# A change to a kernel

A Trainium2 kernel in raw Bass. Each change is traced through the code before it is run; then its result is given, and at the end why.

## The inputs

The reference program's inputs, by name, type and shape:

~~~text
x: float32 [8, 128, 256]
ctx_2048: float32 [8, 128, 256]
mask_BxS2_bk0: bool [8, 128]
g_xattn: float32 [4]
g_ffn: float32 [4]
L0_xattn_time_decay: float32 [256]
L0_xattn_time_first: float32 [256]
L0_ffn_Wr: float32 [8, 256]
L0_ffn_Wg: float32 [8, 176, 256]
L0_ffn_Wu: float32 [8, 176, 256]
L0_ffn_Wd: float32 [8, 256, 176]
L0_ffn_Wsg: float32 [352, 256]
L0_ffn_Wsu: float32 [352, 256]
L0_ffn_Wsd: float32 [256, 352]
L1_ffn_norm_w: float32 [256]
L1_ffn_gate_w: float32 [32, 256]
L1_ffn_w13: float32 [32, 256, 256]
L1_ffn_w2: float32 [32, 128, 256]
L1_ffn_shared_gate_w: float32 [256, 128]
L1_ffn_shared_up_w: float32 [256, 128]
L1_ffn_shared_down_w: float32 [128, 256]
L2_xattn_Wq: float32 [256, 256]
L2_xattn_Wk: float32 [256, 256]
L2_xattn_Wv: float32 [256, 256]
L2_ffn_Wg: float32 [8, 256, 256]
L2_ffn_Wu: float32 [8, 256, 256]
L2_ffn_Wd: float32 [8, 256, 256]
L2_ffn_Ga: float32 [2, 256, 64]
L2_ffn_Gb: float32 [2, 64, 256]
L2_ffn_Ua: float32 [2, 256, 64]
L2_ffn_Ub: float32 [2, 64, 256]
L2_ffn_Da: float32 [2, 256, 64]
L2_ffn_Db: float32 [2, 64, 256]
L2_ffn_Wr: float32 [256, 8]
L2_ffn_temperature: float32 [1]
L3_xattn_wq: float32 [256, 256]
L3_xattn_bq: float32 [256]
L3_xattn_wkv: float32 [512, 256]
L3_xattn_bkv: float32 [512]
L3_xattn_wp: float32 [256, 256]
L3_xattn_bp: float32 [256]
L3_ffn_router_w: float32 [8, 256]
L3_ffn_gate_w: float32 [8, 512, 256]
L3_ffn_up_w: float32 [8, 512, 256]
L3_ffn_down_w: float32 [8, 256, 512]
~~~

## The kernel

This version passes the check below. Parts that the changes do not touch are left out, as marked.

~~~python
from contextlib import ExitStack
import numpy as np
import concourse.bass as bass
from concourse import mybir
from concourse.alu_op_type import AluOpType as ALU
STAGES = 8
F32 = mybir.dt.float32
F16 = mybir.dt.float16
BF16 = mybir.dt.bfloat16
U8 = mybir.dt.uint8
ACT = mybir.ActivationFunctionType
AX = mybir.AxisListType
P = 128
B, S, D = 8, 128, 256
T = B * S
KD = D // P
HALF = T // 2
# ... lines 18 to 22 left out
E1, F1 = 32, 128
# ... lines 24 to 29 left out
NT = (NT0, NT1, NT2, NT3)
EXPERTS = (E0, E1, E2, E3)
ROUTER_AT = (0, E0, E0 + E1, E0 + E1 + E2)
# ... lines 33 to 38 stand in the diff
GOLDEN_LOWER = float(0.5 - np.log(4.0 / 3.0))
# ... lines 40 to 43 left out
ROUND = 1.5 * 2.0 ** 23
def build(nc, a, out):
    with ExitStack() as ctx:
        def sb(name, shape, dt=F32):
            return ctx.enter_context(nc.sbuf_tensor(name, shape, dt))
        sems = {}
        def sem(name, k=None):
            key = name if k is None else f"{name}_{k}"
            if key not in sems:
                sems[key] = ctx.enter_context(nc.semaphore(key))
            return sems[key]
        ps = ctx.enter_context(nc.psum_tensor("ps", [P, 8, 512], F32))
        x = sb("x", [P, B, D])
# ... lines 57 to 62 stand in the diff
        ident = sb("ident", [P, P])
        ident16 = sb("ident16", [P, P], F16)
# ... lines 65 to 71 stand in the diff
        veps = sb("veps", [P, B])
        rstd = sb("rstd", [P, B])
        rms = sb("rms", [P, B])
# ... lines 75 to 80 stand in the diff
        wdec = sb("wdec", [P, KD])
        tinv = sb("tinv", [P, 1])
        mask8 = sb("mask8", [P, B, S], U8)
        k2T = sb("k2T", [P, B, H2 // 4, S], F16)
# ... lines 85 to 105 left out
            def take(self, shape, dt=F32, rows=P):
                n = 1
                for k in shape:
                    n *= k
                words = n if dt == F32 else (n + 1) // 2
                v = arena[0:rows, self.at:self.at + words]
                self.at += words
                assert self.at <= ARENA, self.at
                if dt != F32:
                    v = v.bitcast(dt)
                if len(shape) > 1:
                    names = "abcdef"[:len(shape)]
                    v = v.rearrange(f"p ({' '.join(names)}) -> p {' '.join(names)}",
                                    **{c: k for c, k in zip(names[1:], shape[1:])})
                return v
# ... lines 121 to 123 left out
        ar = Arena()
        LW = B * SEG
# ... lines 126 to 128 left out
        wk_bb = ar.take([LW + 1])
# ... lines 130 to 136 stand in the diff
        wq_f = wb[:, 0, :].rearrange("p (w o d) -> p w o d", w=2, o=KD)
        wq_i = wb[:, 1, 0:HALF].bitcast(BF16).rearrange("p (w o d) -> p w o d", w=2, o=KD)
        wq_diag = wb[:, 1, HALF:T].rearrange("p (k o) -> p k o", k=4)
        ar = Arena()
        a1_mask = ar.take([B, S])
        a1_neg = ar.take([B, S])
        a1_p = ar.take([B, S])
        a1_pT = ar.take([B, S])
        a1_s = ar.take([6, B])
# ... lines 146 to 152 stand in the diff
        f_wT = ar.take([T], rows=E1)
# ... lines 154 to 162 left out
        m_sel = ar.take([B, E1])
        m_last = ar.take([B, E1])
        m_raw = ar.take([T], rows=E1)
        m_selT = ar.take([T], rows=E1)
        m_cum = ar.take([T], rows=E1)
# ... lines 168 to 176 stand in the diff
        ar = Arena()
        a2_q = ar.take([B, H2, DH2])
        a2_st = ar.take([B, H2, 4, DH2], F16)
        a2_qT = ar.take([2, H2 // 4, S], F16)
# ... lines 181 to 184 left out
        ar = Arena()
# ... lines 186 to 197 left out
        def bank(k):
            return ps[:, k, :]
# ... lines 200 to 205 stand in the diff
            return 2 * tiles(L)
        def slot_tiles(L, slot):
            return sum((NT[m] + 1 - slot) // 2 for m in range(L))
        def wb_loads(L, slot):
            return slot_tiles(L, slot) + (slot_tiles(1, slot) if L else 0)
        def at(n, j, per=2):
            return n if j is None else per * j + n
        def turns_before(s):
            return s if s < 7 else 6
        @block.sync
        def _(sp):
# ... lines 217 to 221 left out
            sp.dma_start(normw[:, :], a["norm_w"]).then_inc(sem("small_in"), 16)
# ... lines 223 to 227 left out
            for k in range(LORA_T):
                if k:
                    sp.wait_ge(sem("folded_out"), 16 * k)
                if k % (F2 // P) == 0:
                    if k:
                        sp.wait_ge(sem("fold_mm"), k)
                    sp.dma_start(lora[:, :, :], a["lora"][:, k * P // F2]).then_inc(sem("lora_in"), 16)
# ... lines 235 to 238 left out
            sp.dma_start(wr[:, :, :], a["wr"]).then_inc(sem("late_in"), 16)
            sp.dma_start(wq2[:, :, :], a["wq2"]).then_inc(sem("late_in"), 16)
            sp.dma_start(bq3[:, :], a["bq3"].partition_broadcast(P)).then_inc(sem("late_in"), 16)
            sp.dma_start(bp3[:, :], a["bp3"].partition_broadcast(P)).then_inc(sem("late_in"), 16)
            sp.dma_start(mask8[:, :, :].rearrange("p b s -> p (b s)"),
                         a["mask"].rearrange("b s -> (b s)").partition_broadcast(P)).then_inc(sem("late_in"), 16)
            sp.wait_ge(sem("ones"), 1)
            for L in range(2):
                sp.dma_start(routed[L][EXPERTS[L]].rearrange("(p k) -> p k", p=P), ones[:, 0:T // P]).then_inc(sem("ones_out"), 16)
            sp.wait_ge(sem("ones_out"), 16 * 2)
# ... lines 249 to 257 stand in the diff
                    sp.wait_ge(sem("wT_ready", 1), 1)
                else:
                    sp.wait_ge(sem("wT_half"), (2, None, 4, 6)[L])
# ... lines 261 to 267 stand in the diff
                sp.dma_start(wb[:, slot, :], routed[L][row].partition_broadcast(P))\
# ... lines 269 to 280 stand in the diff
                    if i >= 2:
                        w_load(a["w0"][i], i % 2, i - 1)
                        sp.wait_ge(sem("sw_done"), 2 * i - 2)
                    for lo, hi, row in PIECES[i]:
# ... lines 285 to 299 left out
            def loads_3():
                per = F3 // P
# ... lines 302 to 314 left out
            sp.wait_ge(sem("late_in"), 16 * 5)
        @block.gpsimd
        def _(pool):
            steps = [0]
            def link(ins):
                steps[0] += 1
                ins.then_inc(sem("pool_step"), 1)
                pool.wait_ge(sem("pool_step"), steps[0])
# ... lines 323 to 358 left out
            def whole_weights():
# ... lines 360 to 367 left out
                for k in range(4):
                    ins = nc.gpsimd.tensor_scalar(wq_diag[:, k, :], ident[:, :], wq_s[:, 1, k:k + 1], None, ALU.mult)
                ins.then_inc(sem("wq_diag"), 1)
            def keys_2():
                for b in range(B):
# ... lines 373 to 388 left out
                    ins = nc.gpsimd.tensor_tensor(k_st[:, sl, :, 3, :], raw, k_st[:, sl, :, 2, :], ALU.subtract)
                    ins.then_inc(sem("k2_split"), 1)
                    pool.wait_ge(sem("k2_split"), b + 1)
            def sw(L, k, half, j=None):
                loads = 32 if L == 0 else 16
                arrived = 16 * wb_loads(L, k % 2) + loads * (k // 2 + 1)
                n = halves(L) + 2 * k + half + 1
                pool.wait_ge(sem("silu_done"), at(n, j, 4))
# ... lines 397 to 403 stand in the diff
                for k in range(2):
                    for half in range(2):
                        sw(L, k, half)
                with pool.Fori(0, TURNS[L]) as j:
# ... lines 408 to 421 left out
            if STAGES > 2:
                pool.wait_ge(sem("late_in"), 16 * 5)
# ... lines 424 to 449 left out
        def _(act):
            act.wait_ge(sem("small_in"), 16 * 5)
            nc.scalar.activation(tg[:, :], gates[:, :], ACT.Tanh).then_inc(sem("tg"), 1)
            nc.scalar.activation(wdec[:, :], td[:, :], ACT.Exp).then_inc(sem("decay"), 1)
            def turned(s, dst, scale=None):
                for half in range(2):
                    act.wait_ge(sem("turn"), 2 * turns_before(s) + half + 1)
                    for c in range(KD):
                        src = bank(2 * c + half)
                        o = dst(c, half)
                        if len(o.shape) == 3:
# ... lines 461 to 466 stand in the diff
                return lambda c, half: t[:, c, half * (B // 2):(half + 1) * (B // 2), 1:SEG]
            act.wait_ge(sem("wkv_edges"), 5)
            for half in range(2):
                act.wait_ge(sem("ctxT_turn"), half + 1)
                for c in range(KD):
                    nc.scalar.activation(seg_of(ctxT)(c, half), bank(4 + 2 * c + half).rearrange("p (b s) -> p b s", b=B // 2),
                                         ACT.Copy).then_inc(sem("ctxT_ready"), 1)
# ... lines 474 to 479 left out
            for k in range(LORA_T):
# ... lines 481 to 483 left out
                nc.scalar.activation(fold_add[:, 0:2 * D], bank(4), ACT.Copy).then_inc(sem("fold_add"), 1)
                nc.scalar.activation(fold_add[:, 2 * D:3 * D], ps[:, 5, 0:D], ACT.Copy).then_inc(sem("fold_add"), 1)
# ... lines 486 to 491 left out
            for b in range(B):
# ... lines 493 to 496 left out
                nc.scalar.activation(k_raw[:, sl, :], ps[:, 6, 0:D], ACT.Copy).then_inc(sem("k2_raw"), 1)
# ... lines 498 to 508 left out
                nc.scalar.activation(k3T[:, b, :, :].rearrange("p g s -> p (g s)"), bank(4), ACT.Copy).then_inc(sem("k3_ready"), 1)
# ... lines 510 to 516 left out
            nc.scalar.activation(wscale[:, :, :].rearrange("p a b -> p (a b)"), bank(5), ACT.Copy).then_inc(sem("wi"), 1)
# ... lines 518 to 521 left out
            def wT_copy(L):
                n = EXPERTS[L]
                act.wait_ge(sem("w_turn"), L + 1)
                dst = m_raw if L == 1 else f_wT
                for h in range(2):
                    nc.scalar.activation(dst[0:n, h * HALF:(h + 1) * HALF], ps[0:n, 5 + h, :], ACT.Copy)\
                        .then_inc(sem("wT_out" if L == 1 else "wT_half"), 1)
            def silu(L, k, half, j=None):
                n = halves(L) + 2 * k + half + 1
# ... lines 531 to 576 stand in the diff
                turned(2, xT_of)
# ... lines 578 to 580 left out
                for h in range(2):
# ... lines 582 to 588 stand in the diff
                nc.scalar.activation(m_r, ps[0:E1, 0, 0:D], ACT.Copy).then_inc(sem("r_out"), 1)
            if STAGES > 4:
                turned(4, xT_of)
# ... lines 592 to 595 left out
                for b in range(B):
                    act.wait_ge(sem("q2_norm"), b + 1)
                    nc.scalar.activation(a2_st[:, b, :, 1, :], a2_q[:, b, :, :], ACT.Copy).then_inc(sem("q2_hi_act"), 1)
                for n in range(4 * B):
# ... lines 600 to 603 left out
                    nc.scalar.activation(a2_p[:, n % 2, :, :, :].rearrange("p j g s -> p (j g s)"),
# ... lines 605 to 611 stand in the diff
                                     scale=tinv[:, 0:1]).then_inc(sem("golden_tanh"), 1)
                act.wait_ge(sem("golden_dist"), 1)
                nc.scalar.activation(f_w[:, :, 0:E2], f_a, ACT.Exp, scale=-1.0 / 0.1).then_inc(sem("golden_exp"), 1)
                nc.scalar.activation(f_b, f_a, ACT.Exp, scale=-1.0 / 0.3).then_inc(sem("golden_exp"), 1)
                ffn(2)
            if STAGES > 6:
# ... lines 618 to 628 left out
                for b in range(B):
# ... lines 630 to 634 left out
                    for h in range(2):
# ... lines 636 to 638 left out
                        nc.scalar.activation(a3_pT[:, 8 * h:8 * h + 8, :].rearrange("p h s -> p (h s)"),
# ... lines 640 to 646 stand in the diff
        def _(pe):
            def turn(s, src=xn):
                for t in range(B):
                    pe.wait_ge(sem("xn_ready"), B * s + t + 1)
                    for c in range(KD):
                        last = nc.tensor.transpose(ps[:, 2 * c + t // 4, (t % 4) * S:(t % 4 + 1) * S],
# ... lines 653 to 667 stand in the diff
                pe.wait_ge(sem("w_ready"), L + 1)
                for t in range(B):
                    last = nc.tensor.transpose(ps[0:n, 5 + t // 4, (t % 4) * S:(t % 4 + 1) * S],
                                               f_w[:, t, 0:n], ident[:, :])
                if L == 1:
                    for t in range(B):
                        last = nc.tensor.transpose(ps[0:n, (7, 4)[t // 4], (t % 4) * S:(t % 4 + 1) * S],
                                                   m_sel[:, t, :], ident[:, :])
# ... lines 676 to 717 stand in the diff
                gate_up(L, 0, 1)
                turn_w(L)
                if L == 1:
# ... lines 721 to 723 left out
                    last.then_inc(sem("last_turn"), 1)
                    pe.wait_ge(sem("last_out"), 1)
# ... lines 726 to 729 left out
                    last.then_inc(sem("xs_mm"), 1)
# ... lines 731 to 740 left out
                with pe.Fori(0, TURNS[L]) as j:
                    pair(2, j)
                    pair(3, j)
                if NT[L] % 2:
# ... lines 745 to 751 stand in the diff
                    pe.wait_ge(sem("r_out"), 1)
                    for t in range(B):
                        nc.tensor.matmul(ps[:, 4 + t // 2, (t % 2) * D:(t % 2 + 1) * D], m_dropT[:, t * S:(t + 1) * S], m_r,
                                         start=False, stop=False, skip_group_check=True)
# ... lines 756 to 789 left out
            for b in range(B):
# ... lines 791 to 800 left out
                nc.tensor.matmul(bank(5), ones[0:1, :], bkv3[:, :], start=False, stop=True).then_inc(sem("kv3_mm"), 1)
# ... lines 802 to 824 left out
            for c in range(KD):
                pe.wait_ge(sem("wkv_y"), c + 1)
                if c == 0:
                    pe.wait_ge(sem("turned"), 2 * KD)
# ... lines 829 to 833 left out
            pe.wait_ge(sem("k2_ready"), B)
# ... lines 835 to 840 stand in the diff
                turn(2)
                pe.wait_ge(sem("turned"), 2 * KD * 3)
# ... lines 843 to 860 left out
            if STAGES > 4:
                turn(4)
                pe.wait_ge(sem("turned"), 2 * KD * 5)
# ... lines 864 to 979 left out
        def _(dve):
            steps = [0]
            def link(ins):
                steps[0] += 1
                ins.then_inc(sem("dve_step"), 1)
                dve.wait_ge(sem("dve_step"), steps[0])
            def layer_norm(s, signal=True):
# ... lines 987 to 989 left out
                for t in range(B):
                    ins = nc.vector.bn_aggr(mv[:, t, :], stats[:, t, :])
# ... lines 992 to 994 left out
                for t in range(B):
                    ins = nc.vector.tensor_scalar(xn[:, t, :], x[:, t, :], mv[:, t, 0:1], rstd[:, t:t + 1],
                                                  ALU.subtract, ALU.mult)
                    if signal:
                        ins.then_inc(sem("xn_ready"), 1)
# ... lines 1000 to 1003 left out
            def wkv():
# ... lines 1005 to 1007 left out
                for c in range(KD):
                    dve.wait_ge(sem("turned"), 2 * KD)
                    k = wk_k[:, c, :, :].rearrange("p b s -> p (b s)")
                    pp = wk_pp[:, 1:LW + 1]
                    before = wk_pp[:, 0:LW]
# ... lines 1013 to 1020 left out
                for c in range(KD):
# ... lines 1022 to 1030 left out
                    link(nc.vector.reciprocal(wk_d[:, 0, :], wk_d[:, 0, :]))
                    ins = nc.vector.tensor_tensor(wk_k[:, c, :, :].rearrange("p b s -> p (b s)"), wk_d[:, 0, :], wk_d[:, 1, :], ALU.mult)
# ... lines 1033 to 1041 stand in the diff
                link(ins)
# ... lines 1043 to 1052 left out
            def softmax(L):
# ... lines 1054 to 1059 left out
                nc.vector.tensor_tensor(lg, scores, spread(mx, n), ALU.subtract).then_inc(sem("router_arg"), 1)
# ... lines 1061 to 1064 left out
            def before(v):
# ... lines 1066 to 1071 left out
            def make_tri():
                link(nc.vector.memset(f_tri, 0.0))
                for e in range(1, E0):
                    ins = nc.vector.memset(f_tri[:, e, 0:e], 1.0)
                link(ins)
            def hidden(L, k, half, j=None):
# ... lines 1078 to 1087 stand in the diff
                if before:
                    e = k - 1 if j is None else 2 * j + (k - 1)
# ... lines 1090 to 1127 stand in the diff
                link(nc.vector.tensor_reduce(f_rk, f_cmp, AX.X, ALU.add))
# ... lines 1129 to 1131 left out
            if STAGES > 2:
# ... lines 1133 to 1141 left out
                nc.vector.tensor_tensor(a1_p, a1_p, spread(a1_s[:, 1, :], S), ALU.subtract).then_inc(sem("a1_arg"), 1)
# ... lines 1143 to 1147 left out
                for b in range(B):
                    ins = nc.vector.scalar_tensor_tensor(x[:, b, :], ps[:, b // 2, (b % 2) * D:(b % 2 + 1) * D],
                                                         a1_s[:, 4, b:b + 1], x[:, b, :], ALU.mult, ALU.add)
                link(ins)
            if STAGES > 3:
# ... lines 1153 to 1157 left out
                link(nc.vector.scalar_tensor_tensor(flat, xn[:, :, :].rearrange("p t d -> p (t d)"), tg[:, 5:6], flat, ALU.mult, ALU.add))
                dve.wait_ge(sem("rms"), 1)
# ... lines 1160 to 1165 stand in the diff
                nc.vector.tensor_copy(m_x[:, :, 0:E1], f_w)
                for t in range(B):
                    ins = nc.vector.max(m_top[:, t, :], f_w[:, t, :])
                link(ins)
                link(nc.vector.memset(m_top[:, :, TOP1:8], -1.0))
                for t in range(B):
                    ins = nc.vector.match_replace(m_rep[:, t, :], m_top[:, t, :], m_x[:, t, :], -2.0)
# ... lines 1173 to 1177 left out
                nc.vector.tensor_tensor(f_w, f_w, spread(f_s8[:, 4, :], E1), ALU.mult).then_inc(sem("w_ready"), 1)
                dve.wait_ge(sem("wT_out"), 4)
                link(nc.vector.tensor_tensor_scan(m_cum, m_selT, m_zero, 0.0, ALU.add, ALU.add))
                nc.vector.scalar_tensor_tensor(f_wT, m_cum, float(CAPACITY), m_raw, ALU.is_le, ALU.mult)\
                    .then_inc(sem("wT_ready", 1), 1)
                nc.vector.scalar_tensor_tensor(m_dropT, m_cum, float(CAPACITY), m_raw, ALU.is_gt, ALU.mult)\
# ... lines 1184 to 1189 stand in the diff
                groups = a2_q.rearrange("p b h d -> p (b h) d")
# ... lines 1191 to 1209 left out
                for b in range(B):
# ... lines 1211 to 1215 left out
                    ins = nc.vector.tensor_tensor(a2_o, pv[:, :, 0:DH2], a2_rc.unsqueeze(2).to_broadcast((P, H2, DH2)), ALU.mult)
                    ins.then_inc(sem("o2"), 1)
                    dve.wait_ge(sem("o2"), b + 1)
# ... lines 1219 to 1225 stand in the diff
                dve.wait_ge(sem("golden_tanh"), 1)
# ... lines 1227 to 1252 left out
            if STAGES > 6:
                def whole(src, k):
                    amax, scale, inv = (a3_s[:, k, i, :] for i in range(3))
# ... lines 1256 to 1258 left out
                    for t in range(B):
                        ins = nc.vector.tensor_scalar(a3_y[:, t, :], src[:, t, :], inv[:, t:t + 1], ROUND, ALU.mult, ALU.add)
# ... lines 1261 to 1264 left out
                def whole_out(k):
                    dve.wait_ge(sem("whole_mm", k), 1)
                    for t in range(B):
                        ins = nc.vector.scalar_tensor_tensor(a3_y[:, t, :], ps[:, t // 2, (t % 2) * D:(t % 2 + 1) * D],
# ... lines 1269 to 1281 left out
                for b in range(B):
# ... lines 1283 to 1291 left out
                    def out_3(b):
# ... lines 1293 to 1295 left out
                        for i in range(4):
                            ins = nc.vector.tensor_tensor(a3_o[:, b, :].rearrange("p (g i d) -> p i g d", i=4, d=DH3)[:, i, :, :],
                                                          pv[:, 4 * i:4 * i + 4, 0:DH3],
                                                          a3_rc[:, 4 * i:4 * i + 4].unsqueeze(2).to_broadcast((P, 4, DH3)), ALU.mult)
                        ins.then_inc(sem("o3"), 1)
# ... lines 1301 to 1307 left out
                flat = x[:, :, :].rearrange("p t d -> p (t d)")
# ... lines 1309 to 1314 stand in the diff
                link(nc.vector.tensor_tensor(f_eq, f_cmp, f_w[:, :, 0:E3].unsqueeze(2).to_broadcast((P, B, E3, E3)), ALU.mult))
# ... lines 1316 to 1325 left out
def pack_tiles(gate, up, down):
# ... lines 1327 to 1330 left out
    first = [pad(m).reshape(n, P, KD, P).transpose(0, 3, 2, 1).reshape(n, P, D) for m in (gate, up)]
# ... lines 1332 to 1359 left out
    both = np.concatenate([i["L2_xattn_Wk"], i["L2_xattn_Wv"]])
# ... lines 1361 to 1380 left out
~~~

## The check

Each version is built for the chip and then run in the instruction-level simulator with its race detector on. The run must end, and the outputs must be finite and agree with the reference within bounds. A version can fail by a data race, a semaphore race, a deadlock, NaN or inf, wrong values, a read of memory that it has not written, or a refusal by the build. The simulator fills memory that was never written with NaN and refuses most reads of bytes that still belong to an earlier tile.

## Change 1, to the kernel above

~~~diff
--- before.py
+++ after.py
@@ -33,6 +33,7 @@
 ROUTERS = E0 + E1 + E2 + E3
 TOP0, TOP1 = 2, 4
 CAPACITY = 2 * T * TOP1 // E1
+WSCALE = 64.0
 WROW = 3 * D
 LORA_E, LORA_R = 2, 64
 GOLDEN_CENTER = float(1.0 / np.e)
@@ -57,6 +58,7 @@
         xn = sb("xn", [P, B, D])
         turned_buf = sb("turned_buf", [P, KD * B * SEG])
         xT = turned_buf[:, 0:KD * T].rearrange("p (c t) -> p c t", c=KD)
+        x16 = turned_buf[:, 0:KD * T].bitcast(F16).rearrange("p (i c t) -> p i c t", i=2, c=KD)
         wk_k = turned_buf[:, :].rearrange("p (c b s) -> p c b s", c=KD, b=B)
         ctx_sb = sb("ctx_sb", [P, B, D])
         ctxT = sb("ctxT", [P, KD, B, SEG])
@@ -65,7 +67,9 @@
         identb = sb("identb", [P, P], BF16)
         gates = sb("gates", [P, 8])
         tg = sb("tg", [P, 8])
+        tg_ffn = sb("tg_ffn", [P, 8])
         wr = sb("wr", [P, KD, ROUTERS])
+        wr16 = sb("wr16", [P, 2, KD, ROUTERS], F16)
         normw = sb("normw", [P, KD])
         stats = sb("stats", [P, B, 6])
         mv = sb("mv", [P, B, 2])
@@ -75,6 +79,7 @@
         mhalf = sb("mhalf", [P, 256])
         ones = sb("ones", [P, P])
         W = sb("W", [P, 2, WROW])
+        W16 = sb("W16", [P, 2, 2, WROW], F16)
         wb = sb("wb", [P, 2, T])
         td = sb("td", [P, KD])
         tf = sb("tf", [P, KD])
@@ -130,7 +135,8 @@
         wk_d = ar.take([2, LW])
         wk_e = ar.take([KD, 4, LW])
         wk_ev = ar.take([2, LW])
-        lora = sb("lora", [LORA_R, 6, D])
+        lora = W16[0:LORA_R, :, :, :].rearrange("p a b c -> p (a b c)").bitcast(F32)\
+            .rearrange("p (k d) -> p k d", d=D)
         fold = W[:, 0, :]
         fold_add = W[:, 1, :]
         wq_s = sb("wq_s", [P, 3, 4])
@@ -146,7 +152,8 @@
         ar = Arena()
         f_s = ar.take([2, HALF])
         f_sw = ar.take([2, HALF])
-        f_h = ar.take([2, T])
+        f_h = ar.take([2, HALF])
+        f_h16 = ar.take([2, 2, T], F16)
         f_lg = ar.take([B, E1])
         f_w = ar.take([B, E1])
         f_s8 = ar.take([6, B])
@@ -168,9 +175,10 @@
         m_zero = ar.take([T], rows=E1)
         m_dropT = ar.take([T], rows=E1)
         m_lastT = ar.take([T], rows=E1)
-        m_xs = ar.take([KD, E1])
+        m_xs = ar.take([2, KD, E1], F16)
         m_ss = ar.take([1])
-        m_hs = ar.take([2, 1])
+        m_hs = ar.take([1])
+        m_hs16 = ar.take([2, 2], F16)
         m_rT = ar.take([KD, E1])
         m_r = ar.take([D], rows=E1)
         x_rms = xn
@@ -200,6 +208,7 @@
         def seq_heads(k):
             return ps[:, k, :].bitcast(F16)
         TURNS = [(NT[L] - 2) // 2 for L in range(4)]
+        MID_TURNS = TURNS[:3] + [TURNS[3] - 1]
         def tiles(L):
             return sum(NT[:L])
         def halves(L):
@@ -249,9 +258,9 @@
             def source(L, i):
                 return folded[i] if L == 2 and i < LORA_T else a[f"w{L}"][i]
             def head_loads(L):
-                if L > 0:
-                    sp.wait_ge(sem("down_done"), tiles(L))
                 for i in range(2):
+                    if L > 0:
+                        sp.wait_ge(sem("wd_lo"), tiles(L) - (NT[L - 1] + 1 - i) % 2)
                     sp.dma_start(W[:, i, :], source(L, i)).then_inc(sem("w_in", i), 16)
             def routed_out(L):
                 if L == 1:
@@ -261,7 +270,7 @@
                 sp.dma_start(routed[L][0:EXPERTS[L], :], f_wT[0:EXPERTS[L], :]).then_inc(sem("routed_out"), 16)
                 sp.wait_ge(sem("routed_out"), 16 * (L + 1))
             def w_load(src, slot, before):
-                sp.wait_ge(sem("down_done"), before)
+                sp.wait_ge(sem("wd_lo"), before)
                 sp.dma_start(W[:, slot, :], src).then_inc(sem("w_in", slot), 16)
             def wb_load(L, row, slot, before):
                 sp.wait_ge(sem("sw_done"), before)
@@ -269,12 +278,14 @@
                     .then_inc(sem("wb_in", slot), 16)
             def tile_loads(L, i, row, e=None, per=0):
                 if e is None:
-                    if i >= 2:
-                        w_load(source(L, i), i % 2, tiles(L) + i - 1)
-                    wb_load(L, row, i % 2, halves(L) + 2 * i - 2)
+                    src, before = source(L, i), tiles(L) + i - 1
+                    twice = 2 * before
                 else:
-                    w_load(a[f"w{L}"][e * per + i], i % 2, e * per + (tiles(L) + i - 1))
-                    wb_load(L, row, i % 2, e * (2 * per) + (halves(L) + 2 * i - 2))
+                    src, before = a[f"w{L}"][e * per + i], e * per + (tiles(L) + i - 1)
+                    twice = e * (2 * per) + 2 * (tiles(L) + i - 1)
+                if e is not None or i >= 2:
+                    w_load(src, i % 2, before)
+                wb_load(L, row, i % 2, twice)
             def loads_0():
                 sp.wait_ge(sem("wi"), 2)
                 for i in range(NT0):
@@ -397,7 +408,7 @@
                 if half == 0:
                     pool.wait_ge(sem("wb_in", k % 2), at(arrived, j, loads))
                 if tiles(L) + k:
-                    pool.wait_ge(sem("h_done"), at(n - 2, j, 4))
+                    pool.wait_ge(sem("h_full"), at(n - 2, j, 4))
                 nc.gpsimd.tensor_tensor(f_sw[:, half, :], f_s[:, half, :], wb[:, k % 2, half * HALF:(half + 1) * HALF],
                                         ALU.mult).then_inc(sem("sw_done"), 1)
             def ffn(L):
@@ -461,6 +472,12 @@
                             src = src.rearrange("p (b s) -> p b s", b=B // 2)
                         nc.scalar.activation(o, src, ACT.Copy, scale=1.0 if scale is None else scale(c))\
                             .then_inc(sem("turned"), 1)
+            def turned_16(s, scale=None):
+                for half in range(2):
+                    act.wait_ge(sem("turn"), 2 * turns_before(s) + half + 1)
+                    for c in range(KD):
+                        nc.scalar.activation(x16[:, 0, c, half * HALF:(half + 1) * HALF], bank(2 * c + half), ACT.Copy,
+                                             scale=1.0 if scale is None else scale(c)).then_inc(sem("turned"), 1)
             def xT_of(c, half):
                 return xT[:, c, half * HALF:(half + 1) * HALF]
             def seg_of(t):
@@ -531,46 +548,70 @@
                 act.wait_ge(sem("gu_done"), at(n, j, 4))
                 if tiles(L) + k:
                     act.wait_ge(sem("sw_done"), at(n - 2, j, 4))
-                nc.scalar.activation(f_s[:, half, :], bank(half), ACT.Silu).then_inc(sem("silu_done"), 1)
+                nc.scalar.activation(f_s[:, half, :], bank(half), ACT.Silu, scale=1.0 / WSCALE).then_inc(sem("silu_done"), 1)
+            def gu_hi(L, k, j=None):
+                act.wait_ge(sem("w_in", k % 2), at(16 * (slot_tiles(L, k % 2) + k // 2 + 1), j, 16))
+                if tiles(L) + k >= 2:
+                    act.wait_ge(sem("gu_done"), at(halves(L) + 2 * k - 2, j, 4))
+                    if L == 1 and k >= 2:
+                        act.wait_ge(sem("star_mm"), at(k - 1, j))
+                nc.scalar.activation(W16[:, k % 2, 0, 0:2 * D], W[:, k % 2, 0:2 * D], ACT.Copy, scale=WSCALE)\
+                    .then_inc(sem("wgu_hi"), 1)
+            def down_hi(L, k, j=None):
+                if tiles(L) + k >= 2:
+                    act.wait_ge(sem("down_done"), at(tiles(L) + k - 1, j))
+                nc.scalar.activation(W16[:, k % 2, 0, 2 * D:3 * D], W[:, k % 2, 2 * D:3 * D], ACT.Copy, scale=WSCALE)\
+                    .then_inc(sem("wd_hi"), 1)
+            def h_hi(L, k, half, j=None):
+                act.wait_ge(sem("h_full"), at(halves(L) + 2 * k + half + 1, j, 4))
+                if tiles(L) + k >= 2 and half == 0:
+                    act.wait_ge(sem("down_done"), at(tiles(L) + k - 1, j))
+                nc.scalar.activation(f_h16[:, k % 2, 0, half * HALF:(half + 1) * HALF], f_h[:, half, :], ACT.Copy)\
+                    .then_inc(sem("h_hi"), 1)
+            def tile(L, k, j=None, last=False, meanwhile=None):
+                down_hi(L, k, j)
+                silu(L, k, 0, j)
+                if meanwhile:
+                    meanwhile()
+                if not last:
+                    gu_hi(L, k + 1, j)
+                h_hi(L, k, 0, j)
+                silu(L, k, 1, j)
+                if L == 1 and k < E1:
+                    silu_star(k, j)
+                h_hi(L, k, 1, j)
             def silu_star(k, j=None):
                 n = k + 1
                 act.wait_ge(sem("star_mm"), at(n, j))
                 if k >= 1:
                     act.wait_ge(sem("star_done"), at(n - 1, j))
-                nc.scalar.activation(m_ss, ps[:, 0, 0:1], ACT.Silu).then_inc(sem("star_silu"), 1)
+                nc.scalar.activation(m_ss, ps[:, 0, 0:1], ACT.Silu, scale=1.0 / WSCALE).then_inc(sem("star_silu"), 1)
             def ffn(L):
-                for half in range(2):
-                    silu(L, 0, half)
-                if L != 1:
+                def meanwhile():
                     wT_copy(L)
-                else:
-                    wT_copy(1)
-                    for h, bk in ((0, 7), (1, 4)):
-                        nc.scalar.activation(m_selT[:, h * HALF:(h + 1) * HALF], ps[0:E1, bk, :], ACT.Copy)\
-                            .then_inc(sem("wT_out"), 1)
-                    act.wait_ge(sem("last_turn"), 1)
-                    nc.scalar.activation(m_last, ps[:, 5, 0:B * E1].rearrange("p (t e) -> p t e", e=E1), ACT.Copy)\
-                        .then_inc(sem("last_out"), 1)
-                    act.wait_ge(sem("xs_mm"), 1)
-                    for c in range(KD):
-                        nc.scalar.activation(m_xs[:, c, :], ps[:, 6, c * E1:(c + 1) * E1], ACT.Copy, scale=normw[:, c:c + 1])\
-                            .then_inc(sem("xs_out"), 1)
-                    silu_star(0)
-                silu(L, 1, 0)
-                silu(L, 1, 1)
-                if L == 1:
-                    silu_star(1)
-                with act.Fori(0, TURNS[L]) as j:
-                    for k in (2, 3):
-                        for half in range(2):
-                            silu(L, k, half, j)
-                        if L == 1:
-                            silu_star(k, j)
-                if NT[L] % 2:
-                    for half in range(2):
-                        silu(L, NT[L] - 1, half)
+                    if L == 1:
+                        for h, bk in ((0, 7), (1, 4)):
+                            nc.scalar.activation(m_selT[:, h * HALF:(h + 1) * HALF], ps[0:E1, bk, :], ACT.Copy)\
+                                .then_inc(sem("wT_out"), 1)
+                        act.wait_ge(sem("last_turn"), 1)
+                        nc.scalar.activation(m_last, ps[:, 5, 0:B * E1].rearrange("p (t e) -> p t e", e=E1), ACT.Copy)\
+                            .then_inc(sem("last_out"), 1)
+                        act.wait_ge(sem("xs_mm"), 1)
+                        for c in range(KD):
+                            nc.scalar.activation(m_xs[:, 0, c, :], ps[:, 6, c * E1:(c + 1) * E1], ACT.Copy, scale=normw[:, c:c + 1])\
+                                .then_inc(sem("xs_hi"), 1)
+                tile(L, 0, meanwhile=meanwhile)
+                tile(L, 1)
+                with act.Fori(0, MID_TURNS[L]) as j:
+                    tile(L, 2, j)
+                    tile(L, 3, j)
+                for k in range(2 + 2 * MID_TURNS[L], NT[L]):
+                    tile(L, k, last=(k == NT[L] - 1))
             if STAGES > 1:
-                turned(1, xT_of)
+                act.wait_ge(sem("late_in"), 16 * 5)
+                nc.scalar.activation(wr16[:, 0, :, :], wr[:, :, :], ACT.Copy).then_inc(sem("wr_hi"), 1)
+                gu_hi(0, 0)
+                turned_16(1)
                 router_exp(0)
                 ffn(0)
             if STAGES > 2:
@@ -582,7 +623,7 @@
                     nc.scalar.activation(a1_pT[:, 4 * h:4 * h + 4, :].rearrange("p b s -> p (b s)"), bank(6 + h), ACT.Copy)\
                         .then_inc(sem("a1_pT"), 1)
             if STAGES > 3:
-                turned(3, xT_of, lambda c: normw[:, c:c + 1])
+                turned_16(3, lambda c: normw[:, c:c + 1])
                 router_exp(1)
                 ffn(1)
                 act.wait_ge(sem("r_turn"), 1)
@@ -605,7 +646,8 @@
                                          ps[:, 2 * pr:2 * pr + 2, :].rearrange("p j s -> p (j s)"),
                                          ACT.Exp, scale=float(DH2) ** -0.5).then_inc(sem("p2"), 1)
             if STAGES > 5:
-                turned(5, xT_of)
+                gu_hi(2, 0)
+                turned_16(5)
                 act.wait_ge(sem("router"), 3)
                 act.wait_ge(sem("tinv"), 1)
                 nc.scalar.activation(f_lg[:, :, 0:E2], ps[:, 4, 0:B * E2].rearrange("p (t e) -> p t e", e=E2), ACT.Tanh,
@@ -640,7 +682,7 @@
                                              ps[:, 4:6, :].rearrange("p h s -> p (h s)"), ACT.Copy).then_inc(sem("p3T"), 1)
                 whole_turned(1)
             if STAGES > 7:
-                turned(7, xT_of)
+                turned_16(7)
                 router_exp(3)
                 ffn(3)
         @block.tensor
@@ -653,15 +695,17 @@
                                                    src[:, t, c * P:(c + 1) * P], ident[:, :])
                     if t % 4 == 3:
                         last.then_inc(sem("turn"), 1)
+            THREE = ((0, 0), (1, 0), (0, 1))
             def router(L, s):
                 n = EXPERTS[L]
                 for half in range(2):
-                    pe.wait_ge(sem("turned"), 2 * KD * turns_before(s) + KD * (half + 1))
+                    pe.wait_ge(sem("x_lo"), 2 * KD * L + KD * (half + 1))
                     for t in range(4 * half, 4 * half + 4):
                         for c in range(KD):
-                            last = nc.tensor.matmul(ps[:, 4, t * n:(t + 1) * n], xT[:, c, t * S:(t + 1) * S],
-                                                    wr[:, c, ROUTER_AT[L]:ROUTER_AT[L] + n],
-                                                    start=(c == 0), stop=(c == KD - 1))
+                            for i, w in THREE:
+                                last = nc.tensor.matmul(ps[:, 4, t * n:(t + 1) * n], x16[:, i, c, t * S:(t + 1) * S],
+                                                        wr16[:, w, c, ROUTER_AT[L]:ROUTER_AT[L] + n],
+                                                        start=(c == 0 and i + w == 0), stop=(c == KD - 1 and w == 1))
                 last.then_inc(sem("router"), 1)
             def turn_w(L):
                 n = EXPERTS[L]
@@ -676,42 +720,50 @@
                 last.then_inc(sem("w_turn"), 1)
             def gate_up(L, k, half, j=None):
                 if half == 0:
-                    pe.wait_ge(sem("w_in", k % 2), at(16 * (slot_tiles(L, k % 2) + k // 2 + 1), j, 16))
+                    pe.wait_ge(sem("wgu_lo"), at(tiles(L) + k + 1, j))
                 if k >= 1:
-                    pe.wait_ge(sem("h_done"), at(halves(L) + 2 * k + half - 1, j, 4))
+                    pe.wait_ge(sem("h_full"), at(halves(L) + 2 * k + half - 1, j, 4))
                     if L == 1 and half == 0:
                         pe.wait_ge(sem("star_done"), at(k, j))
                 for g in range(2):
                     for c in range(KD):
-                        last = nc.tensor.matmul(bank(2 * g + half), W[:, k % 2, g * D + c * P:g * D + (c + 1) * P],
-                                                xT[:, c, half * HALF:(half + 1) * HALF],
-                                                start=(c == 0), stop=(c == KD - 1))
+                        for i, w in THREE:
+                            last = nc.tensor.matmul(bank(2 * g + half), W16[:, k % 2, w, g * D + c * P:g * D + (c + 1) * P],
+                                                    x16[:, i, c, half * HALF:(half + 1) * HALF],
+                                                    start=(c == 0 and i + w == 0), stop=(c == KD - 1 and w == 1))
                 last.then_inc(sem("gu_done"), 1)
             def down(L, k, half, j=None, first=False, final=False):
-                pe.wait_ge(sem("h_done"), at(halves(L) + 2 * k + half + 1, j, 4))
+                if half == 0:
+                    pe.wait_ge(sem("wd_lo"), at(tiles(L) + k + 1, j))
+                pe.wait_ge(sem("h_lo"), at(halves(L) + 2 * k + half + 1, j, 4))
                 for t in range(4 * half, 4 * half + 4):
-                    last = nc.tensor.matmul(ps[:, 4 + t // 2, (t % 2) * D:(t % 2 + 1) * D],
-                                            f_h[:, k % 2, t * S:(t + 1) * S], W[:, k % 2, 2 * D:3 * D],
-                                            start=(first and t % 2 == 0), stop=final, skip_group_check=True)
+                    for w, i in THREE:
+                        last = nc.tensor.matmul(ps[:, 4 + t // 2, (t % 2) * D:(t % 2 + 1) * D],
+                                                f_h16[:, k % 2, i, t * S:(t + 1) * S], W16[:, k % 2, w, 2 * D:3 * D],
+                                                start=(first and t % 2 == 0 and i + w == 0), stop=final,
+                                                skip_group_check=True)
                 if half == 1:
                     last.then_inc(sem("down_done"), 1)
             def star(k, j=None, own=True, before=True):
-                pe.wait_ge(sem("h_done"), at(halves(1) + 2 * k + 1, j, 4))
+                pe.wait_ge(sem("h_full"), at(halves(1) + 2 * k + 1, j, 4))
                 if k == 0:
-                    pe.wait_ge(sem("xs_out"), KD)
+                    pe.wait_ge(sem("xs_lo"), KD)
                 if before:
                     pe.wait_ge(sem("star_done"), at(k, j))
-                e = k if j is None else 2 * j + k
+                e = at(k, j)
                 if own:
                     for g in range(2):
                         for c in range(KD):
-                            last = nc.tensor.matmul(ps[:, 2 * g, 0:1], W[:, k % 2, g * D + c * P:g * D + (c + 1) * P],
-                                                    m_xs[:, c, bass.ds(e, 1)],
-                                                    start=(c == 0), stop=(c == KD - 1))
+                            for w, i in THREE:
+                                last = nc.tensor.matmul(ps[:, 2 * g, 0:1], W16[:, k % 2, w, g * D + c * P:g * D + (c + 1) * P],
+                                                        m_xs[:, i, c, bass.ds(e, 1)],
+                                                        start=(c == 0 and i + w == 0), stop=(c == KD - 1 and i == 1))
                 if before:
                     for c in range(KD):
-                        last = nc.tensor.matmul(ps[:, 2, 2 + c:3 + c], W[:, (k + 1) % 2, 2 * D + c * P:2 * D + (c + 1) * P],
-                                                m_hs[:, (k + 1) % 2, :], start=True, stop=True)
+                        for w, i in THREE:
+                            last = nc.tensor.matmul(ps[:, 2, 2 + c:3 + c],
+                                                    W16[:, (k + 1) % 2, w, 2 * D + c * P:2 * D + (c + 1) * P],
+                                                    m_hs16[:, (k + 1) % 2, i:i + 1], start=(i + w == 0), stop=(i == 1))
                 last.then_inc(sem("star_mm"), 1)
             def ffn(L):
                 gate_up(L, 0, 0)
@@ -745,7 +797,7 @@
                     pair(NT[L] - 1)
                 if L == 1:
                     pe.wait_ge(sem("star_done"), E1 + 1)
-                    pe.wait_ge(sem("h_done"), halves(2))
+                    pe.wait_ge(sem("h_full"), halves(2))
                     for c in range(KD):
                         last = nc.tensor.transpose(ps[0:E1, 0, c * P:(c + 1) * P], m_rT[:, c, :], ident[:, :])
                     last.then_inc(sem("r_turn"), 1)
@@ -835,6 +887,7 @@
             if STAGES > 1:
                 pe.wait_ge(sem("late_in"), 16 * 5)
                 turn(1)
+                pe.wait_ge(sem("wr_lo"), 1)
                 router(0, 1)
                 ffn(0)
             if STAGES > 2:
@@ -1033,9 +1086,10 @@
                     ins.then_inc(sem("wkv_y"), 1)
                     dve.wait_ge(sem("wkv_y"), c + 1)
                 dve.wait_ge(sem("tg"), 1)
+                link(nc.vector.tensor_scalar(tg_ffn[:, :], tg[:, :], 1.0 / WSCALE, None, ALU.mult))
                 dve.wait_ge(sem("wkv_turn"), 1)
-                add_banks(0, 0)
-            def add_banks(first, gate):
+                add_banks(0, 0, tg)
+            def add_banks(first, gate, tg):
                 for b in range(4):
                     xs = x[:, 2 * b:2 * b + 2, :].rearrange("p t d -> p (t d)")
                     ins = nc.vector.scalar_tensor_tensor(xs, ps[:, first + b, :], tg[:, gate:gate + 1], xs, ALU.mult, ALU.add)
@@ -1078,10 +1132,28 @@
                 n = halves(L) + 2 * k + half + 1
                 dve.wait_ge(sem("sw_done"), at(n, j, 4))
                 dve.wait_ge(sem("gu_done"), at(n, j, 4))
-                if k >= 2 and half == 0:
-                    dve.wait_ge(sem("down_done"), at(tiles(L) + k - 1, j))
-                nc.vector.tensor_tensor(f_h[:, k % 2, half * HALF:(half + 1) * HALF], bank(2 + half),
-                                        f_sw[:, half, :], ALU.mult).then_inc(sem("h_done"), 1)
+                nc.vector.scalar_tensor_tensor(f_h[:, half, :], bank(2 + half), 1.0 / WSCALE, f_sw[:, half, :],
+                                               ALU.mult, ALU.mult).then_inc(sem("h_full"), 1)
+            def h_lo(L, k, half, j=None):
+                hi, lo = (f_h16[:, k % 2, i, half * HALF:(half + 1) * HALF] for i in range(2))
+                dve.wait_ge(sem("h_hi"), at(halves(L) + 2 * k + half + 1, j, 4))
+                nc.vector.tensor_tensor(lo, f_h[:, half, :], hi, ALU.subtract).then_inc(sem("h_lo"), 1)
+            def gu_lo(L, k, j=None):
+                dve.wait_ge(sem("wgu_hi"), at(tiles(L) + k + 1, j))
+                nc.vector.scalar_tensor_tensor(W16[:, k % 2, 1, 0:2 * D], W[:, k % 2, 0:2 * D], WSCALE,
+                                               W16[:, k % 2, 0, 0:2 * D], ALU.mult, ALU.subtract).then_inc(sem("wgu_lo"), 1)
+            def down_lo(L, k, j=None):
+                dve.wait_ge(sem("wd_hi"), at(tiles(L) + k + 1, j))
+                nc.vector.scalar_tensor_tensor(W16[:, k % 2, 1, 2 * D:3 * D], W[:, k % 2, 2 * D:3 * D], WSCALE,
+                                               W16[:, k % 2, 0, 2 * D:3 * D], ALU.mult, ALU.subtract).then_inc(sem("wd_lo"), 1)
+            def x_lo(s, L):
+                for half in range(2):
+                    for c in range(KD):
+                        n = KD * half + c + 1
+                        dve.wait_ge(sem("turned"), 2 * KD * turns_before(s) + n)
+                        hi, lo = (x16[:, i, c, half * HALF:(half + 1) * HALF] for i in range(2))
+                        nc.vector.scalar_tensor_tensor(lo, bank(2 * c + half), normw[:, c:c + 1] if L == 1 else 1.0, hi,
+                                                       ALU.mult, ALU.subtract).then_inc(sem("x_lo"), 1)
             def star(k, j=None, own=True, before=True):
                 n = k + 1
                 dve.wait_ge(sem("star_mm"), at(n, j))
@@ -1090,38 +1162,43 @@
                     ins = nc.vector.tensor_copy(m_rT[:, :, bass.ds(e, 1)], ps[:, 2, 2:4].unsqueeze(2))
                 if own:
                     dve.wait_ge(sem("star_silu"), at(n, j))
-                    ins = nc.vector.tensor_tensor(m_hs[:, k % 2, :], ps[:, 2, 0:1], m_ss, ALU.mult)
+                    nc.vector.scalar_tensor_tensor(m_hs, ps[:, 2, 0:1], 1.0 / WSCALE, m_ss, ALU.mult, ALU.mult)\
+                        .then_inc(sem("star_full"), 1)
+                    dve.wait_ge(sem("star_full"), at(n, j))
+                    nc.vector.tensor_copy(m_hs16[:, k % 2, 0:1], m_hs).then_inc(sem("star_hi"), 1)
+                    dve.wait_ge(sem("star_hi"), at(n, j))
+                    ins = nc.vector.tensor_tensor(m_hs16[:, k % 2, 1:2], m_hs, m_hs16[:, k % 2, 0:1], ALU.subtract)
                 ins.then_inc(sem("star_done"), 1)
+            def tile(L, k, j=None, last=False):
+                down_lo(L, k, j)
+                hidden(L, k, 0, j)
+                if not last:
+                    gu_lo(L, k + 1, j)
+                h_lo(L, k, 0, j)
+                if L == 1:
+                    star(k, j, own=(k < E1), before=(k > 0))
+                hidden(L, k, 1, j)
+                h_lo(L, k, 1, j)
             def ffn(L):
-                if L == 1:
-                    hidden(1, 0, 0)
-                    star(0, before=False)
-                    hidden(1, 0, 1)
-                    hidden(1, 1, 0)
-                    star(1)
-                    hidden(1, 1, 1)
-                else:
-                    for k in range(2):
-                        for half in range(2):
-                            hidden(L, k, half)
-                with dve.Fori(0, TURNS[L]) as j:
-                    for k in (2, 3):
-                        hidden(L, k, 0, j)
-                        if L == 1:
-                            star(k, j)
-                        hidden(L, k, 1, j)
-                if NT[L] % 2:
-                    hidden(L, NT[L] - 1, 0)
-                    star(NT[L] - 1, own=False)
-                    hidden(L, NT[L] - 1, 1)
+                tile(L, 0)
+                tile(L, 1)
+                with dve.Fori(0, MID_TURNS[L]) as j:
+                    tile(L, 2, j)
+                    tile(L, 3, j)
+                for k in range(2 + 2 * MID_TURNS[L], NT[L]):
+                    tile(L, k, last=(k == NT[L] - 1))
                 dve.wait_ge(sem("down_done"), tiles(L + 1))
-                add_banks(4, 4 + L)
+                add_banks(4, 4 + L, tg_ffn)
             dve.wait_ge(sem("x_in"), 16)
             layer_norm(0)
             weight_scales()
             wkv()
             if STAGES > 1:
+                dve.wait_ge(sem("wr_hi"), 1)
+                nc.vector.tensor_tensor(wr16[:, 1, :, :], wr[:, :, :], wr16[:, 0, :, :], ALU.subtract).then_inc(sem("wr_lo"), 1)
+                gu_lo(0, 0)
                 layer_norm(1)
+                x_lo(1, 0)
                 make_tri()
                 softmax(0)
                 before(f_w[:, :, 0:E0])
@@ -1160,6 +1237,7 @@
                 for t in range(B):
                     nc.vector.tensor_scalar(x_rms[:, t, :], xn[:, t, :], rms[:, t:t + 1], None, ALU.mult)\
                         .then_inc(sem("xn_ready"), 1)
+                x_lo(3, 1)
                 nc.vector.memset(m_zero, 0.0)
                 nc.vector.memset(m_x[:, :, E1:E1 + 8], -1.0)
                 softmax(1)
@@ -1184,6 +1262,10 @@
                     .then_inc(sem("drop_ready"), 1)
                 nc.vector.scalar_tensor_tensor(m_lastT, m_cum, float(CAPACITY), m_selT, ALU.is_equal, ALU.mult)\
                     .then_inc(sem("last_ready"), 1)
+                dve.wait_ge(sem("xs_hi"), KD)
+                for c in range(KD):
+                    nc.vector.scalar_tensor_tensor(m_xs[:, 1, c, :], ps[:, 6, c * E1:(c + 1) * E1], normw[:, c:c + 1],
+                                                   m_xs[:, 0, c, :], ALU.mult, ALU.subtract).then_inc(sem("xs_lo"), 1)
                 ffn(1)
             if STAGES > 4:
                 layer_norm(4)
@@ -1219,7 +1301,9 @@
                     link(nc.vector.scalar_tensor_tensor(x[:, b, :], a2_o.rearrange("p h d -> p (h d)"), tg[:, 2:3], x[:, b, :],
                                                         ALU.mult, ALU.add))
             if STAGES > 5:
+                gu_lo(2, 0)
                 layer_norm(5)
+                x_lo(5, 2)
                 make_tri()
                 w, lg, dist, fb = f_w[:, :, 0:E2], f_lg[:, :, 0:E2], f_a, f_b
                 zone = f_rk
@@ -1309,6 +1393,7 @@
                 link(nc.vector.scalar_tensor_tensor(flat, a3_y.rearrange("p t d -> p (t d)"), tg[:, 3:4], flat, ALU.mult, ALU.add))
             if STAGES > 7:
                 layer_norm(7)
+                x_lo(7, 3)
                 make_tri()
                 softmax(3)
                 before(f_w[:, :, 0:E3])
~~~

### Trace

1. Hunks in order.
- `WSCALE = 64.0`; `x16` is an f16 view of `turned_buf` [2, KD, T].
- New `tg_ffn`, `wr16`, `W16` [2 slots, hi/lo, 768]; `lora` becomes a view of `W16`.
- Arena: `f_h` [2, HALF], `f_h16`, f16 `m_xs`, `m_hs`, `m_hs16`.
- `MID_TURNS[3] = TURNS[3] - 1`.
- Sync: `head_loads` and `w_load` gate on `wd_lo`; `tile_loads` is rewritten.
- Pool: `h_done` becomes `h_full`.
- ScalarE: `turned_16`, `gu_hi`, `down_hi`, `h_hi`, `tile`, `wr_hi`, `xs_hi`.
- TensorE: three f16 products per matmul, gated on `x_lo`, `wgu_lo`, `wd_lo`, `h_lo`, `xs_lo`, `wr_lo`; banks 0-3 and 4-7.
- VectorE: the lo halves, `star_full`, `star_hi`, `add_banks` with `tg_ffn`.

2. Shapes and operands. `x16`: 2048 words are 4096 f16 = 2×2×1024. `lora`: 3072 f16 = 1536 words = 6×256. `m_hs16` is 2 words, and `i:i + 1` starts on a 2-byte boundary. The Trainium skill, "SBUF — State Buffer", asks only for element-size alignment. Each new VectorE instruction has at most one PSUM tensor input, and the f16 outputs go to SBUF. `ARENA` and most allocations are left out, so no total can be formed; the FFN arena grows by about 1024 words.

3. Does `gu_hi(0, 0)` overwrite `lora` while the fold reads it? It waits for `w_in` slot 0 at 16, the first load into `W[:, 0]`, which is also `fold`. The printed fold loop is paced by `fold_mm` and `folded_out`. The wait between the fold and `head_loads(0)` is left out.

4. Does every tile get one `gu_hi`/`gu_lo`? `star_done` at `E1 + 1` gives NT1 = 33 and TURNS[1] = 15. The removed odd tail called `star`, so the other NT are even.
- L=0: `gu_hi(0, 0)` is explicit. The last trip, j = (NT0-4)/2, calls `gu_hi(0, 4, j)`, which waits for `w_in` 16·(NT0/2+1). That is tile 0 of layer 1 in slot 0, and `wgu_hi` becomes tiles(1)+1, the value `gate_up(1, 0, 0)` expects on `wgu_lo`.
- L=1: j=14 prepares tile 32; the tail k=32 has `last=True`, and `gu_hi(2, 0)` is explicit.
- L=2 prefetches tile 0 of layer 3 as L=0 does.
- L=3 runs one trip fewer, and its tail stops at `last`.
The counts agree on ScalarE, VectorE and TensorE.

5. Is `W` reloaded too early? `w_load` of tile i waits for `wd_lo` ≥ tiles+i-1, the `down_lo` of tile i-2. That instruction waited on `wd_hi`, and `gu_lo` of the same tile stands earlier on VectorE and waited on `wgu_hi`. `wd_lo` rises only when `down_lo` completes, which stands later in VectorE's stream than that `gu_lo`, so the earlier read is over. `head_loads(1)`: i=0 gives tiles(1)-1, tile NT0-2 in slot 0; i=1 gives tiles(1). `head_loads(2)`: i=0 gives tiles(2), tile 32 in slot 0; i=1 gives tiles(2)-1, tile 31. `twice` equals `halves(L) + 2 * i - 2`, unchanged in value.

6. Is `W16` overwritten under TensorE? `gu_hi` for tile k waits for `gu_done` halves+2k-2, both halves of tile k-2, and in L=1 for `star_mm` k-1, which is `star(k-2)`; j=14 gives 31, `star(30)`. `down_hi(k)` waits for `down_done` tiles+k-1. `star(k-1)` also reads that down slot, but `silu_star(k-1)` precedes `down_hi(k)` on ScalarE and waited for `star_mm` at k.
At the odd boundary `gu_hi(2, 0)` waits for halves(2)-2 while tile 32 held slot 0. ScalarE already passed `gu_done` halves(2) in `silu(1, 32, 1)`. `down_hi(2, 0)` waits one short too, yet it follows `turned_16(5)`, behind layer norms that follow `dve.wait_ge(sem("down_done"), tiles(L + 1))`. The lo writes inherit these orders through `wgu_hi` and `wd_hi`.

7. `f_h` is now single per half. `h_hi` waits on `h_full`, `h_lo` on `h_hi`, `down` on `h_lo`. Can `hidden(k, 0)` overwrite before `h_lo(k-1, 0)` has read? It waits on `sw_done`, behind `silu(k, 0)`, behind `h_hi(k-1, 1)`, which waited for the `h_full` issued after that `h_lo`. For half 1 the chain runs through `h_hi(k, 0)`. `f_h16` slot k%2 is guarded by `down_done` tiles+k-1 in `h_hi` at half 0.

8. `x16` and banks 0-3. `x_lo` waits for `turned` n = 2·half+c+1, the ScalarE copy of the same bank, so the two engines never share a bank. `router` waits for `x_lo` 4L+2 and 4L+4 before `gate_up` rewrites banks 0-3. Bank 6 is read by VectorE after `xs_hi` = KD, and `down` writes it only after `h_lo`, later in VectorE's stream. `normw` reaches VectorE through `turned`.

9. Star. `m_hs` is written, then `star_full`, then the hi copy, then `star_hi`, then the lo; both count k+1 for k = 0..31. The next write of `m_hs` waits for `star_mm`, which waited for `star_done`. k=32 has `own=False` and no `silu_star`.

10. Is there a cycle? Tile k: `gu_hi(k+1)` needs a load gated by `wd_lo` of k-1, already passed. VectorE's `star(k)` needs `silu_star(k)`, after `silu(k, 1)`, which needs `gate_up(k, 1)` and so `h_full` of (k-1, 1); none of these needs `hidden(k, 1)`. In L=1 `meanwhile` runs after `silu(1, 0, 0)`, whose `wgu_lo` came from layer 0, and `xs_hi` depends on `w_turn`, `last_turn` and `xs_mm`, none fed by VectorE's `ffn(1)`. The prefetch needs `head_loads(L+1)` issued before layer L ends; its gates are met by then. The Sync call order and `pair` are left out.

11. Accumulation flags. The Trainium skill, "PSUM — Partial Sum Buffer", warns that a start clears the bits of the whole bank. In `router`, `gate_up` and `star` each group finishes its products before the next start. In `down`, start is set only at `first and t % 2 == 0 and i + w == 0`; odd t overwrites on its first product and adds afterwards. `THREE` gives hi·hi, lo·hi and hi·lo under either naming.

12. Scales. Gate: Silu with 1/64. Up: 1/64 in `hidden` and `star`. Down carries 64, removed by `tg_ffn`. `m_r` comes from `W16` down weights, so the dropped-token term in banks 4-7 carries 64 as well. `add_banks(0, 0, tg)` stays unscaled. The omitted lo·lo term is near 2⁻²² relative. f16 overflow in `W16` would need weights above about 1000.

13. Weighing. No printed line leads to a failure. The open points are arena space, the unseen Sync order and f16 range. The riskiest new access is `down_hi` overwriting the slot that `star` reads, closed by `act.wait_ge(sem("star_mm"), at(n, j))` in `silu_star`; next comes the reload of `W`, closed by the `wd_lo` wait. The version is expected to pass.

Verdict before the run: it passes the check (chance of passing: 74 in 100).

### Result

The version passed the check.

## Why change 1 passed

A near version failed with a data race:

~~~text
PsumBankConflict: PSUM bank conflict (core 0): DVE READ(ps) and the earlier Activation READ(ps) both use PSUM bank 6, partitions 0-31, and nothing orders them: the earlier instruction is Activation instruction #198 and engine DVE is only synchronized with Activation instructions through #197.
Prior Instruction I-1147 : ACT Activation out=[dt.float16@arena_set+30720:[[33200, 128], [1, 32]]] in=[dt.float32@ps_set+3104:[[4096, 128], [1, 32]], 0, dt.float32@normw_set+1:[[2, 128], [1, 1]], 0] func=ActivationFunctionType.Copy  update:S[xs_hi]++1
[cut]
~~~

From that version to this one:

~~~diff
--- before.py
+++ after.py
@@ -1263,6 +1263,6 @@
                 nc.vector.scalar_tensor_tensor(m_lastT, m_cum, float(CAPACITY), m_selT, ALU.is_equal, ALU.mult)\
                     .then_inc(sem("last_ready"), 1)
+                dve.wait_ge(sem("xs_hi"), KD)
                 for c in range(KD):
-                    dve.wait_ge(sem("xs_hi"), c + 1)
                     nc.vector.scalar_tensor_tensor(m_xs[:, 1, c, :], ps[:, 6, c * E1:(c + 1) * E1], normw[:, c:c + 1],
                                                    m_xs[:, 0, c, :], ALU.mult, ALU.subtract).then_inc(sem("xs_lo"), 1)
~~~

The near version broke at PSUM bank 6 in layer 1. The change gives it a second reader: ScalarE copies `ps[:, 6, c * E1:(c + 1) * E1]` into the hi half of `m_xs`, and VectorE reads the same columns for the lo half.

The Trainium skill, "PSUM — Partial Sum Buffer", states the deciding rule: two engines on one bank and quadrant collide, reads against reads and disjoint columns included, and colliding readers mostly get wrong data.

`dve.wait_ge(sem("xs_hi"), KD)` stands before the loop, so both ScalarE copies (KD = 2) have completed before VectorE's first read.

The near version waited for `c + 1` inside the loop. That orders the data in `m_xs[:, 0, c, :]`, but VectorE's c = 0 read can overlap ScalarE's c = 1 copy. The message names that copy: I-1147 reads `ps_set+3104` = 6·512 + 32, writes f16 into the arena and increments `xs_hi`. It is Activation #198, while VectorE was synchronized only through #197, likely the c = 0 copy.

`x_lo` also waits copy by copy and is safe, since `bank(2 * c + half)` gives each copy its own bank. The version before the change had only ScalarE reading there. The chip was not run.

The trace in hindsight. The forecast was right. Step 8 decided it: VectorE reads bank 6 after `xs_hi` = KD. It did not say that `c + 1` would fail, and step 13 ranked `down_hi` and the `W` reload above it.

Step 4 holds in "prefetches tile 0 of layer 3 as L=0 does": with NT2 even, the last trip's `gu_hi(2, 4, j)` waits for `w_in` slot 0 at 16·(`slot_tiles(3, 0)` + 1), the load of tile 0 of layer 3. The even parity of NT2 was inferred, not printed.

Steps 3 and 10 rested on left-out lines; step 4 inferred NT1 = 33. The pass settles arena space, the `lora` alias, the Sync order and f16 range for these inputs, in the simulator only.

To carry over. When a change adds a second engine reading a PSUM bank that another engine evacuates in column pieces, check that its wait covers all of the first engine's accesses to that bank. A per-piece wait alone is enough only where each piece has its own bank or quadrant.
